# A change to a kernel

A Trainium2 kernel in Tile. Each change is traced through the code before it is run; then its result is given, and at the end why.

## The inputs

The reference program's inputs, by name, type and shape:

~~~text
x: float32 [16, 1024, 128]
adj: int32 [16, 1024, 1024]
L0_gnn_W: float32 [128, 128]
L0_gnn_a: float32 [256, 1]
L1_gnn_W: float32 [8, 128, 16]
L1_gnn_a: float32 [8, 32, 1]
L2_gnn_rel_weights: float32 [8, 128, 128]
L2_gnn_self_w: float32 [128, 128]
L2_gnn_self_b: float32 [128]
L2_gnn_ln_gamma: float32 [128]
L2_gnn_ln_beta: float32 [128]
L3_gnn_W: float32 [4, 128, 32]
~~~

## The kernel

This version passes the check below. Parts that the changes do not touch are left out, as marked.

~~~python
import math
from contextlib import ExitStack
import concourse.bass as bass
import concourse.tile as tile
from concourse import bass_isa, mybir
from concourse._compat import with_exitstack
from concourse.masks import make_identity
F32 = mybir.dt.float32
BF16 = mybir.dt.bfloat16
I32 = mybir.dt.int32
AF = mybir.ActivationFunctionType
ALU = mybir.AluOpType
AX = mybir.AxisListType
PSUM = bass.MemoryType.PSUM
P = 128
# ... lines 16 to 38 left out
class Step:
    def __init__(self, engine, us, due, emit, lag, mode):
        self.engine, self.us, self.due, self.emit, self.lag, self.mode = engine, us, due, emit, lag, mode
# ... lines 42 to 46 left out
class Plan:
# ... lines 48 to 51 left out
    WINDOW = {"DVE": 0.35, "SP": 1.64, "POOL": 24.06, "PE": 0.06, "ACT": 0.57}
# ... lines 53 to 62 left out
    def lent(self, pool, tile):
        buf, place = Buf(pool, "lent"), Place(tile)
        buf.place, place.holder = place, buf
        self.places[pool].append(place)
        return buf
    def user(self, pool, due, bufs, makers):
        self.users.setdefault(pool, []).append((due, bufs, makers))
    def step(self, engine, us, due, emit, reads=(), writes=(), lag=None, holds=(), floor=0.0, mode="full"):
        s = Step(engine, us, due, emit, self.LAG if lag is None else lag, mode)
        s.ready = floor
        for buf in holds:
            s.bufs.append(buf)
            buf.left += 1
        follows = set()
        for keys, writing in ((reads, False), (writes, True)):
            for key in keys:
                buf, part = key if isinstance(key, tuple) else (key, None)
                if buf not in s.bufs:
                    s.bufs.append(buf)
                    buf.left += 1
                buf.parts.setdefault(part, [None, []])
                for p, (writer, readers) in buf.parts.items():
                    if part is None or p is None or p == part:
                        if writer:
                            follows.add(writer)
                        if writing:
                            follows.update(readers)
        for keys, writing in ((reads, False), (writes, True)):
            for key in keys:
                buf, part = key if isinstance(key, tuple) else (key, None)
                if writing:
                    for p in list(buf.parts):
                        if part is None or p == part:
                            buf.parts[p] = [s, []]
                else:
                    buf.parts[part][1].append(s)
        if engine in ("ACT", "DVE") and any(buf.pool in self.scarce for buf in s.bufs):
            s.due -= self.URGENT
        follows.discard(s)
        s.waits = len(follows)
        for f in follows:
            f.next.append(s)
        self.steps.append(s)
        return s
    def start(self, s, now):
        t = max(s.ready, now)
        wanted = {}
        for buf in s.bufs:
            if buf.place is None:
                wanted[buf.pool] = wanted.get(buf.pool, 0) + 1
        for pool, count in wanted.items():
            if pool in self.turns and any(b.place is None and b not in s.bufs for b in self.turns[pool][:count]):
                return None
            free = sorted(p.free for p in self.places[pool] if p.holder is None)
# ... lines 117 to 120 left out
    def run(self):
        now = {}
        mode = None
        for pool, users in self.users.items():
            users.sort(key=lambda user: user[0])
            self.turns[pool] = [buf for _, bufs, _ in users for buf in bufs]
            for (_, _, earlier), (_, _, later) in zip(users, users[1:]):
                for s in later:
                    s.waits += len(earlier)
                for f in earlier:
                    f.next.extend(later)
        dues = sorted(self.steps, key=lambda s: -s.due)
        open_steps = {}
        for s in self.steps:
            now.setdefault(s.engine, 0.0)
            open_steps.setdefault(s.engine, [])
            if not s.waits:
                open_steps[s.engine].append(s)
        left = len(self.steps)
        while left:
# ... lines 141 to 144 left out
            for engine, steps in open_steps.items():
                starts = [(self.start(s, now[engine]), s) for s in steps if s.due <= limit]
                starts = [(t, s) for t, s in starts if t is not None]
                if starts:
                    first = min(t for t, _ in starts) + self.WINDOW.get(engine, 0.05)
                    t, s = min(
                        ((t, s) for t, s in starts if t <= first),
                        key=lambda x: x[1].due - self.SAME * (engine == "PE" and x[1].mode == mode),
                    )
                    if best is None or t < best[0]:
# ... lines 155 to 157 left out
            for buf in s.bufs:
                if buf.place is None:
                    buf.place = min((p for p in self.places[buf.pool] if p.holder is None), key=lambda p: p.free)
# ... lines 161 to 165 left out
            if s.engine == "PE":
# ... lines 167 to 169 left out
            for buf in s.bufs:
                buf.used = max(buf.used, end + s.lag + self.SLACK)
# ... lines 172 to 176 left out
            for n in s.next:
                n.ready = max(n.ready, end if n.engine == s.engine and s.lag <= self.LAG else end + s.lag + self.SLACK)
                n.waits -= 1
                if not n.waits:
                    open_steps[n.engine].append(n)
# ... lines 182 to 184 left out
def tile_binary(
# ... lines 186 to 189 left out
    adjT: bass.AP,
    w0: bass.AP,
    a0: bass.AP,
# ... lines 193 to 202 left out
):
    nc = tc.nc
    B, N, F = x.shape
    NB = N // P
    HB = NB // 2
    H1, _, D1 = w1.shape
    H3, _, D3 = w3.shape
    assert F == P and N == 2 * HALF and NB == 8
    assert (H1, D1, H3, D3) == (8, 16, 4, 32) and w0.shape[1] == P and w2.shape[1:] == (P, P)
    G1 = 4
    S3 = 1.0 / math.sqrt(D3)
    SLOT = 2 * P
    W1 = D1 + 1
    F8 = mybir.dt.float8e5
    PAD1 = 32 - W1
    const = ctx.enter_context(tc.tile_pool(name="bconst", bufs=1))
    dram = ctx.enter_context(tc.tile_pool(name="bdram", bufs=1, space=bass.MemoryType.DRAM))
    psum = ctx.enter_context(tc.tile_pool(name="bpsum", bufs=1, space=PSUM))
    wks = [psum.tile([P, 2 * HALF], F32, name=f"wk{n}") for n in range(2)]
    acc1_both = psum.tile([P, 2 * HALF], F32, name="acc1")
    acc1s = [acc1_both[:, n * HALF : (n + 1) * HALF] for n in range(2)]
    acc3s = [psum.tile([P, HALF], F32, name=f"acc3_{n}") for n in range(2)]
    ident = const.tile([P, P], F32, name="b_ident")
    far = const.tile([P, P], BF16, name="far")
    eps = const.tile([P, 1], F32, name="b_eps")
    nc.gpsimd.memset(eps, EPS)
    ones = const.tile([P, D3], F32, name="ones")
    nc.vector.memset(ones, 1.0)
    neg_one = const.tile([P, 1], F32, name="neg_one")
# ... lines 232 to 239 stand in the diff
    LATER3 = -23.76
    LATERX = 326.39
    sbuf = ctx.enter_context(tc.tile_pool(name="bsbuf", bufs=1))
    plan = Plan()
    def places(pool, count, shape, dtype=F32):
        tiles = [sbuf.tile(shape, dtype, name=f"{pool}_{n}") for n in range(count)]
        plan.pool(pool, tiles)
        return tiles
    def little(pool, shape):
        if pool not in plan.places:
            places(pool, 2, shape)
        return Buf(pool, pool)
    def constant(name, shape):
        plan.pool(name, [const.tile(shape, F32, name=name)])
        buf = Buf(name, name)
        buf.cols = shape[1]
        return buf
    w0c = constant("w0c", [P, P + 3])
# ... lines 258 to 261 left out
    identity, farther, heated, square_of = (Buf(name, name) for name in ("ident", "far", "warm", "square"))
    for buf, t in ((identity, ident), (farther, far), (heated, warm)):
# ... lines 264 to 294 left out
    step = plan.step
# ... lines 296 to 303 left out
    def transposes(pt, parts):
        for k, part in enumerate(parts):
            nc.tensor.transpose(pt[:, k * P : (k + 1) * P], part, ident)
    def products(xT, w, due, into, us, floor=0.0):
        out = Buf("wk", "products")
        cols = w.cols
        def emit():
            for k in range(HB):
                nc.tensor.matmul(
                    out.t[:, k * SLOT : k * SLOT + cols],
                    lhsT=xT.t[:, k * P : (k + 1) * P],
                    rhs=w.t,
                    start=True,
                    stop=True,
                )
        step("PE", us, due - 34.04, emit, [xT, w], [out], holds=[into], floor=floor)
        return out, lambda: out.t.rearrange("p (k c) -> p k c", c=SLOT)[:, :, :cols]
    def turned(x_nat, chunk, due):
        pt, xT = Buf("wk", "pt"), Buf("xTc", "xTc")
        step(
            "PE", 0.44, due - 36.91, lambda: transposes(pt.t, [x_nat.t[:, chunk * HB + k, :] for k in range(HB)]),
            [(x_nat, chunk), xT, identity], [pt],
# ... lines 326 to 334 stand in the diff
        step(
            "DVE", 0.62, due + 121.26, lambda: nc.vector.tensor_reduce(tot.t[:, ks], y.t[:, ks, :], AX.X, ALU.add),
            [(y, half)], [(tot, half)],
        )
    def layernorm(y, tot, due, rest=None, half=None):
        off, squared, rstd, shift = (little(n, [P, NB]) for n in ("off", "squared", "rstd", "shift"))
        junk = little("junk", [P, P])
        ks = slice(0, NB) if half is None else slice(half * HB, (half + 1) * HB)
        pairs = range(ks.start // 2, ks.stop // 2)
        tot_of = (tot, half)
        def minus_mean():
            if rest:
                nc.vector.scalar_tensor_tensor(
                    off.t, in0=tot.t, scalar=-1.0 / F, in1=rest.t, op0=ALU.mult, op1=ALU.add
                )
            else:
                nc.vector.tensor_scalar(off.t[:, ks], tot.t[:, ks], -1.0 / F, None, ALU.mult)
        step("DVE", 0.1, due - 286.59, minus_mean, [tot_of, rest] if rest else [tot_of], [off])
# ... lines 353 to 363 left out
        step(
            "ACT", 0.17, due - 218.79,
            lambda: nc.scalar.activation(about.t[:, ks], squared.t[:, ks], AF.Ln, bias=eps, scale=1.0 / F),
            [squared], [about],
        )
        step(
            "ACT", 0.17, due - 223.78,
            lambda: nc.scalar.activation(about.t[:, ks], about.t[:, ks], AF.Exp, scale=-0.5), [], [about],
        )
        step(
            "DVE", 0.1, due - 71.52,
            lambda: nc.vector.tensor_scalar(var.t[:, ks], squared.t[:, ks], -0.5 / F, -0.5 * EPS, ALU.mult, ALU.add),
# ... lines 376 to 378 left out
        def newton():
            y0, y1 = about.t[:, ks], rstd.t[:, ks]
            nc.vector.tensor_tensor(y1, y0, y0, ALU.mult)
            nc.vector.tensor_tensor(y1, y1, var.t[:, ks], ALU.mult)
            nc.vector.scalar_tensor_tensor(y1, in0=y1, scalar=1.5, in1=y0, op0=ALU.add, op1=ALU.mult)
            nc.vector.tensor_tensor(shift.t[:, ks], off.t[:, ks], y1, ALU.mult)
        step("DVE", 0.35, due - 364.11, newton, [about, var, off], [rstd, shift])
# ... lines 386 to 390 left out
        for pair in pairs:
            step("ACT", 0.77, due + pair - 6.48, lambda pair=pair: apply(pair), [shift, rstd], [(y, pair // 2)])
    def rows_everywhere(r, flat, count, due):
        pt, rT = Buf("wk", "pt"), Buf("rT", "rT")
        kept = Buf(f"rows{int(count > 1)}", "rows")
        step(
            "PE", 0.2, due + 127.52, lambda: nc.tensor.transpose(pt.t[: count * NB, :P], flat(r.t), ident), [r, rT, identity], [pt]
        )
        step("ACT", 0.2, due - 468.48, lambda: nc.scalar.copy(rT.t[: count * NB, :], pt.t[: count * NB, :P]), [pt], [rT])
        step(
            "SP", 0.5, due - 648.91,
            lambda: nc.sync.dma_start(
                out=kept.t.rearrange("h (k p) -> (h k) p", p=P), in_=rT.t[: count * NB, :]
            ),
            [rT], [kept], lag=2.5,
        )
        return kept
    def load(due, into, out, in_, part=None):
# ... lines 409 to 433 stand in the diff
            nc.vector.tensor_tensor(aw, a, w, ALU.mult)
            nc.vector.tensor_reduce(w0c.t[:, P : P + 2], aw, AX.X, ALU.add)
            nc.vector.memset(w0c.t[:, P + 2 :], -1.0 / F)
        step("DVE", 0.9, due - 158.18, joined0, [(t, 0)], [w0c, (t, 1)])
        due += 90
        u = Buf("z", "prep")
        load(due - 80.68, w1c, lambda: w1c.t[:, :P].rearrange("p (h o) -> p h o", h=H1), w1.rearrange("h f o -> f h o"), 0)
        load(due + 328.55, u, lambda: u.t[:, : 2 * P], a1.rearrange("h k o -> (h k o)").partition_broadcast(P), 0)
        def joined1():
            a = u.t[:, : 2 * P].rearrange("p (h k d) -> p h k d", h=H1, k=2)
            aw = u.t[:, 2 * P : 4 * P].rearrange("p (k h d) -> p k h d", k=2, h=H1)
            for k in range(2):
                nc.vector.tensor_tensor(
                    aw[:, k], a[:, :, k, :], w1c.t[:, :P].rearrange("p (h o) -> p h o", h=H1), ALU.mult
                )
            nc.vector.tensor_reduce(w1c.t[:, P:], aw.rearrange("p k h d -> p (k h) d"), AX.X, ALU.add)
        step("DVE", 1.1, due - 15.01, joined1, [(u, 0)], [w1c, (u, 1)])
        due += 60
        load(due - 286.56, w2c, lambda: w2c.t[:, P:], w2[1], 0)
        load(due + 16.85, u, lambda: u.t[:, 4 * P : 5 * P], self_w, 2)
        load(due - 510.79, rows["self_b"], lambda: rows["self_b"].t, self_b.partition_broadcast(P))
        pt = Buf("wk", "pt")
        step("PE", 0.2, due + 261.42, lambda: transposes(pt.t, [u.t[:, 4 * P : 5 * P]]), [(u, 2), identity], [pt])
        step("ACT", 0.2, due + 294.55, lambda: nc.scalar.copy(w2c.t[:, :P], pt.t[:, :P]), [pt], [(w2c, 1)])
# ... lines 458 to 466 stand in the diff
                )
        return emit
    graphs = [{} for _ in range(B)]
# ... lines 470 to 492 stand in the diff
                "ACT", 0.5, due - 43.48,
                lambda view=view, chunk=chunk: nc.scalar.copy(
                    hd.t[:, chunk * HB : (chunk + 1) * HB, : P + 2], view()[:, :, : P + 2]
                ),
                [ps], [hd],
            )
            step(
                "ACT", 0.12, due - 340.95,
                lambda view=view, chunk=chunk: nc.scalar.copy(
                    mean.t[:, chunk * HB : (chunk + 1) * HB, :], view()[:, :, P + 2 :]
                ),
                [ps], [(mean, chunk)],
            )
        top = little("top0", [P, 1])
# ... lines 507 to 512 stand in the diff
        step(
            "DVE", 0.15, due + 85.57,
            lambda: nc.vector.tensor_scalar(r.t, hd.t[:, :, P], most.t, 0.0, ALU.add, ALU.max), [hd, most], [r],
        )
        step(
            "DVE", 0.15, due - 408.04,
            lambda: nc.vector.tensor_scalar(rel.t, hd.t[:, :, P + 1], most.t, None, ALU.subtract), [hd, most], [rel],
        )
# ... lines 521 to 527 stand in the diff
            step(
                "SP", 2.0, due - 140.69,
                lambda: nc.sync.dma_start(out=R0.t, in_=kept.t.rearrange("h n -> (h n)").partition_broadcast(P)),
                [kept], [R0], lag=2.0,
            )
        step("ACT", 0.15, due + 63.59, lambda: nc.scalar.activation(q.t, rel.t, AF.Exp, scale=1.0 - SLOPE), [rel], [q])
        step("ACT", 0.15, due + 45.51, lambda: nc.scalar.activation(hd.t[:, :, P], rel.t, AF.Exp, scale=SLOPE), [rel], [hd])
        due += 4
        def scaled(pair):
            for k in (2 * pair, 2 * pair + 1):
                nc.scalar.activation(hd.t[:, k, :P], hd.t[:, k, :P], AF.Copy, scale=hd.t[:, k, P : P + 1])
        for pair in range(4):
            step("ACT", 0.6, due + pair + 176.49, lambda pair=pair: scaled(pair), [], [(hd, pair)])
        step("SP", 2.0, due + 191.1, lambda: nc.sync.dma_start(out=x0.t, in_=natural(x[b])), [], [x0], lag=2.5)
    def layer0(b, due):
        G = graphs[b]
        hd, R0, q, m = G["hd"], G["R0"], G["q0"], G["m"]
        y = G["x1"] = Buf("x1", f"x1_{b}")
        tot = little("tot", [P, NB])
        for half in range(2):
            cols = slice(half * HALF, (half + 1) * HALF)
            av, made = [Buf("acc1", f"av0_{n}") for n in range(2)], []
            def weights(j, z, cols=cols):
                nc.vector.scalar_tensor_tensor(
                    z.t[:, (j % 2) * HALF : (j % 2 + 1) * HALF],
                    in0=R0.t[:, cols],
                    scalar=q.t[:, j : j + 1],
                    in1=m[j].t[:, cols],
                    op0=ALU.max,
                    op1=ALU.mult,
                )
            def weighted(j, z, av=av):
                for k in range(HB):
                    at = (j % 2) * HALF + k * P
                    nc.tensor.matmul(
                        av[k // 2].t.rearrange("p (k c) -> p k c", k=2)[:, k % 2, : P + 1],
                        lhsT=z.t[:, at : at + P],
                        rhs=hd.t[:, j, : P + 1],
                        start=j == 0 and k % 2 == 0,
                        stop=j == NB - 1 and k % 2 == 1,
                        skip_group_check=True,
                    )
            for j in range(NB):
# ... lines 571 to 577 stand in the diff
                rd = little("rd0", [P, 2, 1])
                def share(n=n, rd=rd, half=half, av=av):
                    for k in range(2):
                        nc.scalar.activation(
                            y.t[:, half * HB + 2 * n + k, :],
                            av[n].t.rearrange("p (k c) -> p k c", k=2)[:, k, :P],
                            AF.Relu,
                            scale=rd.t[:, k, :],
                            accum_out=tot.t[:, half * HB + 2 * n + k : half * HB + 2 * n + k + 1],
                        )
                at = due + half * 10 + 10
                step(
                    "DVE", 0.1, at + 1.19,
                    lambda n=n, rd=rd, av=av: nc.vector.reciprocal(
                        rd.t, av[n].t.rearrange("p (k c) -> p k c", k=2)[:, :, P : P + 1]
                    ),
                    [av[n]], [rd],
                )
                step("ACT", 0.68, at - 73.44, share, [av[n], rd], [(y, half), (tot, 2 * half + n)])
            ks = slice(half * HB, (half + 1) * HB)
            step(
                "DVE", 0.6, at - 79.39,
                lambda ks=ks: nc.vector.tensor_tensor(y.t[:, ks, :], y.t[:, ks, :], G["x"].t[:, ks, :], ALU.add),
                [G["x"]], [(y, half)],
            )
        layernorm(y, tot, due + 83.53, G["mean"])
    def before1(b, due):
        G = graphs[b]
        x1 = G["x1"]
        hh = G["hh1"] = Buf("hh1", f"hh1_{b}")
# ... lines 608 to 610 left out
        for chunk in range(2):
            ks = slice(chunk * HB, (chunk + 1) * HB)
            xT = turned(x1, chunk, due + chunk + 27.45)
            ps, view = products(xT, w1c, due + chunk + 38.6, hh, 1.08)
            step(
                "ACT", 0.15, due + chunk - 22.3,
                lambda ks=ks, view=view: nc.scalar.copy(e.t[:, ks, :], view()[:, :, P:]), [ps], [(e, chunk)],
            )
            step(
                "ACT", 0.5, due + chunk + 109.45,
                lambda ks=ks, view=view: nc.scalar.copy(
                    heads()[:, ks, :, :D1], view()[:, :, :P].rearrange("p k (h o) -> p k h o", h=H1)
# ... lines 623 to 627 left out
        step(
            "DVE", 0.2, due - 4.92,
# ... lines 630 to 634 left out
        most = over_partitions(top, bass_isa.ReduceOp.max, [P, H1], due - 70.97)
        rel, q, r = little("rel1", [P, NB, H1]), little("q1", [P, NB, H1]), little("r1", [P, H1, NB])
        G["q1"] = q
        due += 3
        def rows():
            nc.vector.tensor_tensor(
                r.t,
                e.t[:, :, :H1].rearrange("p k h -> p h k"),
                most.t.unsqueeze(2).to_broadcast([P, H1, NB]),
# ... lines 644 to 646 left out
        step("DVE", 0.4, due + 21.99, rows, [e, most], [r])
        step("ACT", 0.2, due + 95.99, lambda: nc.scalar.activation(r.t, r.t, AF.Exp, scale=-(1.0 - SLOPE)), [], [r])
        kept = rows_everywhere(r, lambda t: t.rearrange("p h k -> p (h k)"), H1, due - 92.15)
        G["R"] = [Buf("R", f"R_{b}_{h}") for h in range(H1)]
        for h, R in enumerate(G["R"]):
            if b == 0 and h < G1:
                pt = Buf("wk", "pt")
                step("PE", 1.9, due + h + 356.06, row_by_products(lambda h=h: r.t[:, h, :], pt), [r, identity], [pt])
                step("ACT", 1.0, due + h + 205.6, lambda R=R, pt=pt: nc.scalar.copy(R.t, pt.t), [pt], [R])
                continue
            step(
                "SP", 1.7, due + 60 * (h // G1) + h + 131.27,
                lambda h=h, R=R: nc.sync.dma_start(out=R.t, in_=kept.t[h, :].partition_broadcast(P)),
                [kept], [R], lag=2.0, floor=75.0 if b == 0 else 0.0,
            )
        step(
            "DVE", 0.15, due - 161.27,
            lambda: nc.vector.tensor_tensor(
                rel.t, e.t[:, :, H1:], most.t.unsqueeze(1).to_broadcast([P, NB, H1]), ALU.subtract
            ),
            [e, most], [rel],
        )
        step("ACT", 0.2, due - 14.64, lambda: nc.scalar.activation(q.t, rel.t, AF.Exp, scale=1.0 - SLOPE), [rel], [q])
        step(
            "ACT", 0.2, due + 1.74, lambda: nc.scalar.activation(heads()[:, :, :, D1], rel.t, AF.Exp, scale=SLOPE), [rel], [hh]
        )
        step(
            "DVE", 1.14, due + 226.73,
# ... lines 675 to 682 left out
    def layer1(b, due, span):
        G = graphs[b]
        hh, q, m = G["hh1"], G["q1"], G["m"]
        x2 = G["x2"] = Buf("x2", f"x2_{b}")
        for g in range(2):
            av = [Buf("acc1", f"av1_{half}") for half in range(2)]
            made = []
            def weights(j, c, z, g=g):
                h = g * G1 + c
                nc.vector.scalar_tensor_tensor(
                    z.t, in0=G["R"][h].t, scalar=q.t[:, j, h : h + 1], in1=m[j].t, op0=ALU.max, op1=ALU.mult
# ... lines 694 to 704 left out
            for j in range(NB):
                at = due + span * (g * NB + j) / (2 * NB)
                zs = [Buf("z", f"z1_{j}_{c}") for c in range(G1)]
                for c, z in enumerate(zs):
                    made.append(
                        step(
                            "DVE", 1.195, at + span * c / (2 * NB * G1) + 66.99,
                            lambda j=j, c=c, z=z, f=weights: f(j, c, z), [G["R"][g * G1 + c], q, m[j]], [z],
                        )
                    )
                for half in range(2):
                    step(
                        "PE", 0.87, at + LATER1 - 10.17,
# ... lines 718 to 720 left out
            plan.user("acc1", 129 * b + 99 + 55.5 * g, av, made)
# ... lines 722 to 731 left out
            step(
                "PE", 0.93, at - 88.26,
# ... lines 734 to 737 left out
            step(
                "DVE", 0.36, at - 39.6,
                lambda pn=pn, rd=rd: nc.vector.reciprocal(rd.t, pn()[:, :, :, D1 : D1 + 1]), [pt], [rd],
            )
            step(
                "DVE", 0.6, at - 244.24,
# ... lines 744 to 751 left out
    def last1(b, due):
        G = graphs[b]
        o, x1, e = G["x2"], G["x1"], Buf("short", "e")
        step(
            "ACT", 1.0, due + 28.01, lambda: nc.scalar.activation(e.t, o.t.rearrange("p k f -> p (k f)"), AF.Exp), [o], [e]
        )
        step(
            "DVE", 1.26, due - 39.21,
# ... lines 760 to 762 left out
        step(
            "DVE", 1.26, due - 155.99,
# ... lines 765 to 768 left out
        for half in range(2):
            sums(o, half, tot, due - 191.65)
        layernorm(o, tot, due + 60.81)
    def layer2(b, due):
        G = graphs[b]
        x2, m = G["x2"], G["m"]
        total = G["x3"] = Buf("x3", f"x3_{b}")
        y2 = Buf("y2", "y2")
        first, second, third = slice(0, P), slice(P + 2, 2 * P + 2), slice(2 * P + 2, 3 * P + 2)
        for chunk in range(2):
            ks = slice(chunk * HB, (chunk + 1) * HB)
# ... lines 780 to 783 left out
            step(
                "ACT", 0.47, at + 18.23, lambda ks=ks, view=view: nc.scalar.copy(y2.t[:, ks, first], view()[:, :, P:]),
                [ps], [(y2, chunk)],
            )
            step(
                "DVE", 0.6, at - 15.9,
                lambda ks=ks, view=view, rest=rest: nc.vector.tensor_tensor(
                    rest.t, view()[:, :, P:], y2.t[:, ks, first], ALU.subtract
# ... lines 792 to 794 left out
            step(
                "DVE", 0.6, at - 142.69,
                lambda ks=ks, view=view: nc.vector.tensor_tensor(
                    total.t[:, ks, :], view()[:, :, :P], rows["self_b"].t.unsqueeze(1).to_broadcast([P, HB, P]), ALU.add
# ... lines 799 to 801 left out
            step(
                "ACT", 0.52, at + 31.29, lambda ks=ks, rest=rest: nc.scalar.copy(y2.t[:, ks, second], rest.t),
                [rest], [(y2, chunk)],
            )
            step(
                "DVE", 0.6, at - 158.63,
                lambda ks=ks, rest=rest: nc.vector.tensor_tensor(
                    y2.t[:, ks, third], rest.t, y2.t[:, ks, second], ALU.subtract
# ... lines 810 to 814 left out
        for half in range(2):
            ps = Buf("wk", "av2")
            def summed(k, half=half, ps=ps):
                rows_i = slice((half * HB + k) * P, (half * HB + k + 1) * P)
                for j in range(NB):
                    for n, part in enumerate((slice(0, P + 1), second, third)):
# ... lines 821 to 828 left out
            for k in range(HB):
                step("PE", 1.39, due + 8 * half + 2 * k + 118.74, lambda k=k, f=summed: f(k), [*m, y2], [ps])
# ... lines 831 to 848 left out
            step("DVE", 1.5, at + 612.73, means, [ps], [rd, (total, half), (tot, half)])
# ... lines 850 to 852 left out
        step(
            "DVE", 1.25, due - 254.77,
# ... lines 855 to 859 left out
        step(
            "DVE", 1.25, due - 187.25,
# ... lines 862 to 866 left out
        step(
            "DVE", 1.26, due + 6.03,
# ... lines 869 to 874 left out
        for half in range(2):
            sums(total, half, tot, due - 199.35)
        layernorm(total, tot, due - 27.48)
    def before3(b, due):
        G = graphs[b]
        x3 = G["x3"]
        hhs = G["hh3"] = [Buf("hh3", f"hh3_{b}_{n}") for n in range(2)]
        whTs = G["whT"] = [Buf("whT", f"whT_{b}_{n}") for n in range(2)]
        turns = G["turn"] = [Buf("turn", f"turn_{b}_{n}") for n in range(2)]
        for chunk in range(2):
            xT, ps = turned(x3, chunk, due + chunk - 31.97), Buf("wk", "h3")
            hh, whT, turn = hhs[chunk], whTs[chunk], turns[chunk]
            step(
                "PE", 0.91, due + chunk - 191.44,
# ... lines 889 to 895 left out
            def turned_groups(h, turn=turn, whT=whT):
                rows_h = slice(h * D3, (h + 1) * D3)
                into, of = blocks_of(turn.t[rows_h, :]), blocks_of(whT.t[rows_h, :])
                nc.scalar.copy(into[:, :, h * D3 :], of[:, :, : P - h * D3])
                if h:
                    nc.scalar.copy(into[:, :, : h * D3], of[:, :, P - h * D3 :])
# ... lines 902 to 904 left out
            step(
                "PE", 0.44, due + chunk - 758.58,
                lambda turn=turn, pt=pt: transposes(pt.t, [turn.t[:, k * P : (k + 1) * P] for k in range(HB)]),
                [turn], [pt],
            )
            step(
                "ACT", 0.6, due + chunk + 9.75,
                lambda hh=hh, pt=pt: nc.scalar.copy(hh.t.rearrange("p k c -> p (k c)"), pt.t[:, :HALF]),
                [pt], [hh],
            )
        due += 5
        sq, norms, bound = Buf("short", "sq"), little("norms", [P, NB * H3]), little("bound", [P, 1])
        low = G["low"] = little("low", [P, 1])
        def squared():
            for n, hh in enumerate(hhs):
                nc.scalar.activation(
                    sq.t[:, n * HALF : (n + 1) * HALF], hh.t.rearrange("p k c -> p (k c)"), AF.Square
                )
        step("ACT", 1.08, due - 314.6, squared, hhs, [sq])
        def largest():
# ... lines 925 to 931 stand in the diff
        step("DVE", 0.25, due + 199.39, lowered, [most], [low])
    def layer3(b, due, span):
        G = graphs[b]
        x3, m, whTs, turns, low, hhs = G["x3"], G["m"], G["whT"], G["turn"], G["low"], G["hh3"]
        tot = little("tot", [P, NB])
        gaps = []
        for half in range(2):
            cols = slice(half * HALF, (half + 1) * HALF)
            av = [Buf("acc3", f"av3_{g}") for g in range(2)]
            late = (b, half) >= (B - 2, 0)
            def missing(j, gap, half=half, cols=cols):
                at = b * NB * 2 + (j if b == B - 1 else j * 2 + half)
                nc.scalar.activation(
                    gap.t, m[j].t if b == B - 1 else m[j].t[:, cols], AF.Square, bias=neg_one, accum_out=squares[:, at : at + 1], saturate=False
                )
            def scores(j, gap, sc, whT=whTs[half], cols=cols):
                for h in range(H3):
                    for r in range(4):
# ... lines 950 to 969 left out
            def weighted(j, g, z, av=av):
                for h in range(2):
                    at = D3 * (2 * g + h)
                    for n, lhsT in enumerate((hhs[j // HB].t[:, j % HB, at : at + D3], ones)):
# ... lines 974 to 990 left out
            def totals(j, zs, av=av):
                for h in range(H3):
                    nc.tensor.matmul(
                        av[1].t[32 * h : 32 * h + 32, :],
                        lhsT=ones,
# ... lines 996 to 999 left out
            for j in range(NB):
# ... lines 1001 to 1007 left out
                else:
                    if half == 0:
                        gaps.append(Buf("z", "gap"))
                        gaps[j].view = wide_gap
                    gap = gaps[j]
                if b < B - 1:
                    step(
                        "ACT", 0.68, at + 170.14, lambda j=j, gap=gap, f=missing: f(j, gap), [m[j]], [gap], floor=60.0 + 100 * b
                    )
                elif half == 0:
                    step("ACT", 1.15, at + 316.25, lambda j=j, gap=gap, f=missing: f(j, gap), [m[j], G["x2"]], [gap])
                step(
                    "PE", 1.31, at + 8.96, lambda j=j, gap=gap, sc=sc, f=scores: f(j, gap, sc),
                    [gap, whTs[half], turns[j // HB], low, farther], sc, mode="rows",
                )
                for g in (0, 1):
                    step(
                        "ACT", 1.0, at - 4.05,
                        lambda g=g, sc=sc, zs=zs: nc.scalar.activation(
                            zs[g].t.rearrange("p h n -> p (h n)"), sc[g].t, AF.Exp, bias=low.t, scale=S3
# ... lines 1028 to 1030 left out
                for g in () if late else (0, 1):
                    step(
                        "PE", 0.87, at + LATER3 + 98.07, lambda j=j, g=g, z=zs[g], f=weighted: f(j, g, z),
# ... lines 1034 to 1037 left out
                step(
                    "PE", 0.87, at + LATERX - 249.17, lambda j=j, zs=zs, f=values: f(j, zs),
# ... lines 1040 to 1044 left out
                for z, into in zip(zs, even):
                    step(
                        "DVE", 1.22, at + LATERX + 11.51,
                        lambda z=z, into=into: nc.vector.tensor_tensor(into.t, into.t, z.t, ALU.add), [z], [into],
                    )
                step(
                    "PE", 0.87, at + LATERX + 134.28, lambda j=j, zs=even, f=totals: f(j, zs),
# ... lines 1052 to 1062 left out
            step(
                "PE", 0.93, at - 97.63,
# ... lines 1065 to 1086 left out
            step("DVE", 1.07, at + 17.34, share, [pt], [rd, o])
            ks = slice(half * HB, (half + 1) * HB)
            step(
                "DVE", 0.72, at + 26.67,
                lambda ks=ks, o=o: nc.vector.tensor_tensor(x3.t[:, ks, :], x3.t[:, ks, :], o.t, ALU.add),
# ... lines 1092 to 1094 left out
            if b == B - 1:
                layernorm(x3, tot, at + 24.43, half=half)
                step(
                    "SP", 1.0, at + 293.93,
                    lambda ks=ks: nc.sync.dma_start(out=natural(out[b])[:, ks, :], in_=x3.t[:, ks, :]),
                    [(x3, half)], [], lag=2.5,
                )
        if b < B - 1:
            layernorm(x3, tot, due + span + 101.31)
            step(
                "SP", 2.0, due + span - 151.53, lambda: nc.sync.dma_start(out=natural(out[b]), in_=x3.t), [x3], [], lag=2.5
# ... lines 1106 to 1108 left out
    weights(-173.55)
    for b in range(B):
        at = b * PERIOD
# ... lines 1112 to 1128 left out
    nc.gpsimd.partition_all_reduce(more, more, P, bass_isa.ReduceOp.add)
    nc.vector.tensor_scalar(wrong, more, 0.5, 0.0, ALU.is_le, ALU.is_equal)
@with_exitstack
def tile_general(
# ... lines 1133 to 1135 left out
    adjT: bass.AP,
    w0: bass.AP,
    a0: bass.AP,
# ... lines 1139 to 1147 left out
):
    nc = tc.nc
    B, N, F = x.shape
    NB = N // P
    HB = NB // 2
    H1, _, D1 = w1.shape
    H3, _, D3 = w3.shape
    R = w2.shape[0]
    assert F == P and N == 2 * HALF and NB == 8
    assert (H1, D1, H3, D3) == (8, 16, 4, 32) and w0.shape[1] == P and w2.shape[1:] == (P, P)
    G1 = 4
    S3 = 1.0 / math.sqrt(D3)
    const = ctx.enter_context(tc.tile_pool(name="const", bufs=1))
# ... lines 1161 to 1168 left out
    ident = const.tile([P, P], F32, name="ident")
    make_identity(nc, ident)
# ... lines 1171 to 1173 left out
    nc.sync.dma_start(out=w0_sb, in_=w0)
# ... lines 1175 to 1181 left out
    for name, row in (("b", self_b), ("gamma", gamma), ("beta", beta)):
        rows[name] = const.tile([P, P], F32, name=f"{name}_bc")
        nc.sync.dma_start(out=rows[name], in_=row.partition_broadcast(P))
# ... lines 1185 to 1187 left out
    with tc.tile_pool(name="prep", bufs=1) as prep:
# ... lines 1189 to 1191 left out
        nc.tensor.transpose(pt[:, :P], sw, ident)
        nc.vector.tensor_copy(self_wT, pt[:, :P])
        a0_bc = prep.tile([P, 2, P], F32, name="a0_bc")
        nc.sync.dma_start(
            out=a0_bc.rearrange("p k u -> p (k u)"),
            in_=a0.rearrange("k o -> (k o)").partition_broadcast(P),
# ... lines 1198 to 1202 left out
        nc.sync.dma_start(
            out=a1_bc.rearrange("p h k d -> p (h k d)"),
            in_=a1.rearrange("h k o -> (h k o)").partition_broadcast(P),
# ... lines 1206 to 1218 left out
    def transposed(pool, x_nat, name, **where):
        pt = psum2(f"pt_{name}")
        for k in range(NB):
            nc.tensor.transpose(pt[:, k * P : (k + 1) * P], x_nat[:, k, :], ident)
        xT = pool.tile([P, N], F32, **({"tag": "xT"} | where), name=f"xT_{name}")
# ... lines 1224 to 1232 left out
    def few_columns(pool, xT, w, cols, tag):
# ... lines 1234 to 1242 left out
        got = pool.tile([P, NB, cols], F32, tag=f"few{cols}", name=f"few_{tag}")
        nc.vector.tensor_copy(got.rearrange("p k c -> p (k c)"), ps[:, : NB * cols])
        return got
# ... lines 1246 to 1251 left out
    def over_partitions(pool, v, op, tag):
        got = pool.tile(list(v.shape), F32, tag=f"all{v.shape[1]}", name=f"all_{tag}")
        nc.gpsimd.partition_all_reduce(got, v, P, op)
        return got
    def layernorm(pool, small, y, tag, out_tag="nat"):
# ... lines 1257 to 1264 left out
        got = pool.tile([P, NB, P], F32, tag=out_tag, name=f"ln_{tag}")
        for k in range(NB):
            nc.vector.tensor_scalar(
                got[:, k, :], y[:, k, :], mv[:, k, 0:1], rstd[:, k : k + 1], ALU.subtract, ALU.mult
            )
        return got
    x1_hbm = []
    with (
# ... lines 1273 to 1275 left out
        tc.tile_pool(name="sm0", bufs=2) as small,
    ):
        def layer0(b):
# ... lines 1279 to 1281 left out
            for j in range(NB):
                a = adj_pool.tile([P, N], I32, tag="adj", name=f"adj0_{b}_{j}")
                nc.sync.dma_start(out=a, in_=adjT[b, j * P : (j + 1) * P, :])
                adj.append(a)
# ... lines 1286 to 1289 left out
            tmax = over_partitions(small, tmax, bass_isa.ReduceOp.max, f"t0_{b}")
# ... lines 1291 to 1293 left out
            nc.scalar.activation(q, rel, AF.Exp, scale=1.0 - SLOPE)
            d = small.tile([P, NB], F32, tag="d", name=f"d_{b}")
            nc.scalar.activation(d, rel, AF.Exp, scale=SLOPE)
# ... lines 1297 to 1299 left out
            nc.scalar.activation(r, r, AF.Exp, scale=-(1.0 - SLOPE))
# ... lines 1301 to 1336 left out
            x1_hbm.append(kept)
# ... lines 1338 to 1341 left out
        nc.gpsimd.partition_all_reduce(cmax, top, P, bass_isa.ReduceOp.max)
# ... lines 1343 to 1347 left out
    small = ctx.enter_context(tc.tile_pool(name="sm", bufs=2))
    def lowered(bound, tag):
        low = small.tile([P, 1], F32, tag=f"low{tag[0]}", name=f"low_{tag}")
        nc.vector.tensor_scalar(low, bound, -1.0, EXP_ROOM, ALU.mult, ALU.add)
        nc.vector.tensor_scalar(low, low, 0.0, None, ALU.min)
        return low
    def back(av, tag):
        pt = psum2(f"pb_{tag}")
        for g, ps in enumerate(av):
            oT = sb.tile([P, HALF], F32, tag="oT", name=f"oT_{tag}_{g}")
            nc.scalar.copy(oT, ps)
            for k in range(HB):
                at = (g * HB + k) * P
                nc.tensor.transpose(pt[:, at : at + P], oT[:, k * P : (k + 1) * P], ident)
        return blocks(pt)
    def layer1(b, got):
        x1 = nat1.tile([P, NB, P], F32, tag="nat", name=f"x1in_{b}")
        nc.sync.dma_start(out=x1, in_=natural(x1_hbm[b]))
        xT = transposed(sb, x1, f"1_{b}", tag="xT1", bufs=1)
# ... lines 1367 to 1369 left out
        top = over_partitions(small, top, bass_isa.ReduceOp.max, f"e1_{b}")
        both = small.tile([P, H1], F32, tag="both", name=f"both_{b}")
        nc.vector.tensor_tensor(both, top[:, :H1], top[:, H1:], ALU.add)
        bound = small.tile([P, 1], F32, tag="bound1", name=f"bound1_{b}")
        nc.vector.tensor_reduce(bound, both, AX.X, ALU.max)
        low = lowered(bound, f"1_{b}")
# ... lines 1376 to 1381 left out
        for half in range(2):
            cols = slice(half * HALF, (half + 1) * HALF)
            e_i = []
            for g in range(2):
# ... lines 1386 to 1397 left out
                e_i.append(eg)
# ... lines 1399 to 1410 left out
            for j in range(NB):
                a = adj_pool.tile([P, HALF], I32, tag="adj", name=f"adj_{b}_{half}_{j}")
                nc.sync.dma_start(out=a, in_=adjT[b, j * P : (j + 1) * P, cols])
# ... lines 1414 to 1416 left out
                nc.scalar.activation(tw, tw, AF.Exp)
                for g in range(2):
# ... lines 1419 to 1432 left out
                    nc.scalar.activation(z, z, AF.Exp, bias=low)
# ... lines 1434 to 1460 left out
        nc.scalar.activation(m, m, AF.Exp)
# ... lines 1462 to 1464 left out
        got["x2"], got["kind"] = layernorm(nat, small, m, f"1_{b}"), kind
    def layer2(b, x2, kind, got):
        xT = transposed(sb, x2, f"2_{b}")
# ... lines 1468 to 1488 left out
        def add_means(r, half, parts, mask):
            for k0 in range(0, HB, 2):
                ps = psum1(acc_pool, f"av2_{b}_{r}_{half}_{k0}").rearrange("p (k c) -> p k c", k=2)
                for k in range(2):
                    rows_i = slice((k0 + k) * P, (k0 + k + 1) * P)
                    steps = [(j, n) for j in range(NB) for n in ((0, 1, 2) if j == 0 else (1, 2, 0))]
                    for at, (j, n) in enumerate(steps):
                        part = parts[n][:, j, :]
                        nc.tensor.matmul(
                            ps[:, k, : part.shape[1]],
# ... lines 1499 to 1525 left out
        got["x3"] = layernorm(nat, small, n, f"2b_{b}")
        yield
    def layer3(b, x3, kind):
        xT = transposed(sb, x3, f"3_{b}")
# ... lines 1530 to 1538 left out
        bound = small.tile([P, 1], F32, tag="bound3", name=f"bound3_{b}")
        nc.vector.tensor_reduce(bound, norms, AX.X, ALU.max)
        bound = over_partitions(small, bound, bass_isa.ReduceOp.max, f"3_{b}")
        nc.vector.tensor_scalar(bound, bound, S3, None, ALU.mult)
        low = lowered(bound, f"3_{b}")
# ... lines 1544 to 1546 left out
        for half in range(2):
# ... lines 1548 to 1560 left out
            for j in range(NB):
                z = zp.tile([P, H3, HALF], F32, tag="z", name=f"z3_{b}_{half}_{j}")
                for g in range(2):
# ... lines 1564 to 1573 left out
                    nc.scalar.activation(
                        z[:, 2 * g : 2 * g + 2, :].rearrange("p h n -> p (h n)"), sc, AF.Exp, bias=low, scale=S3
# ... lines 1576 to 1603 left out
    def layers23(b, got):
        yield from layer2(b, got["x2"], got["kind"], got)
        yield from layer3(b, got["x3"], got["kind"])
    def in_turn(*works):
        works = list(works)
        while works:
            works = [w for w in works if next(w, works) is not works]
    graphs = [{} for _ in range(B)]
    in_turn(layer1(0, graphs[0]))
    for b in range(B):
        next_1 = [layer1(b + 1, graphs[b + 1])] if b + 1 < B else []
        in_turn(*next_1, layers23(b, graphs[b]))
@with_exitstack
def tile_adj_resnorm(ctx: ExitStack, tc: tile.TileContext, x, adjT, *weights_and_out, xT):
# ... lines 1618 to 1620 left out
    tile_binary(tc, x, xT, adjT, *weights_and_out, wrong)
    other = nc.values_load(wrong[0:1, 0:1], min_val=0, max_val=1)
    with tc.If(other > 0):
        tile_general(tc, x, adjT, *weights_and_out)
# ... lines 1625 to 1638 left out
def kernel(**inputs):
# ... lines 1640 to 1644 left out
    def given(name, a):
        a = np.ascontiguousarray(a)
        arrays[f"in_{name}_dram"] = a
        return nc.dram_tensor(f"in_{name}_dram", a.shape, mybir.dt.from_np(a.dtype), kind="ExternalInput").ap()
    for name in _INS:
        a = np.asarray(inputs[name])
        args.append(given(name, a.transpose(0, 2, 1) if name == "adj" else a))
    x = np.asarray(inputs["x"])
    xT = given("xT", x.transpose(0, 2, 1))
    args.append(nc.dram_tensor("out_dram", x.shape, F32, kind="ExternalOutput").ap())
# ... lines 1655 to 1658 left out
~~~

## The check

Each version is built for the chip and then run in the instruction-level simulator with its race detector on. The run must end, and the outputs must be finite and agree with the reference within bounds. A version can fail by a data race, a semaphore race, a deadlock, NaN or inf, wrong values, a read of memory that it has not written, or a refusal by the build. The simulator fills memory that was never written with NaN and refuses most reads of bytes that still belong to an earlier tile. Tile gives a tile its slot at its first write; tiles of one tag take their slots in the order in which the code first writes them, while other ready work may be reordered; a deadlock over slots is found when the kernel is built.

## Change 1, to the kernel above

~~~diff
--- before.py
+++ after.py
@@ -232,8 +232,6 @@
     nc.gpsimd.memset(neg_one, -1.0)
     warm = const.tile([P, 1], F32, name="warm")
     nc.gpsimd.memset(warm, 0.0)
-    nc.scalar.preload_act_table_set("natural_log_exp_and_others")
-    nc.scalar.activation(warm, warm, AF.Exp)
     squares = const.tile([P, B * NB * 2 - NB], F32, name="squares")
     degrees = const.tile([P, B * NB, 1], F32, name="degrees")
     LATER1 = 97.64
@@ -326,9 +324,9 @@
         )
         step("ACT", 0.47, due - 26.74, lambda: nc.scalar.copy(xT.t, pt.t[:, :HALF]), [pt], [xT])
         return xT
-    def over_partitions(v, op, shape, due):
+    def over_partitions(v, op, shape, due, op_us=None):
         got = little(f"all{shape[1]}", shape)
-        step("POOL", 1.6, due - 324.65, lambda: nc.gpsimd.partition_all_reduce(got.t, v.t, P, op), [v, heated], [got], lag=0.6)
+        step("POOL", 0.6 if op_us is None else op_us, due - 324.65, lambda: nc.gpsimd.partition_all_reduce(got.t, v.t, P, op), [v, heated], [got], lag=0.6)
         return got
     def sums(y, half, tot, due):
         ks = slice(half * HB, (half + 1) * HB)
@@ -409,25 +407,33 @@
         step("SP", 0.45, due - 100.67, lambda: nc.sync.dma_start(out=out(), in_=in_), [], [(into, part)], lag=3.0)
     def constants(due):
         none = Buf("z", "none")
-        step("DVE", 0.1, due + 60.44, lambda: nc.vector.memset(none.t[:, :P], 0.0), [], [none])
-        step("SP", 0.45, due + 212.96, lambda: nc.sync.dma_start(out=square_of.t, in_=none.t[:, :P]), [none], [square_of], lag=2.5)
-        step(
-            "SP", 0.45, due - 227.01,
-            lambda: nc.sync.dma_start(
-                out=square_of.t.rearrange("p q -> (p q)")[:: P + 1].rearrange("(p c) -> p c", c=1), in_=ones[:, :1]
-            ),
-            [], [square_of], lag=2.5,
-        )
-        step("SP", 0.45, due + 293.76, lambda: nc.sync.dma_start(out=ident, in_=square_of.t), [square_of], [identity], lag=2.5)
+        step("DVE", 0.2, due - 1000, lambda: nc.vector.memset(none.t[:, :P], 0.0), [], [none])
+        for n, (out_, in_) in enumerate(
+            (
+                (lambda: square_of.t, lambda: none.t[:, :P]),
+                (lambda: square_of.t.rearrange("p q -> (p q)")[:: P + 1].rearrange("(p c) -> p c", c=1), lambda: ones[:, :1]),
+                (lambda: ident, lambda: square_of.t),
+            )
+        ):
+            step(
+                "ACT", 0.1, due - 1000,
+                lambda out_=out_, in_=in_: nc.scalar.dma_start(out=out_(), in_=in_()),
+                [none] if n == 0 else [square_of] if n == 2 else [], [square_of] if n < 2 else [identity], lag=2.5,
+            )
+            if n == 0:
+                def table():
+                    nc.scalar.preload_act_table_set("natural_log_exp_and_others")
+                    nc.scalar.activation(warm, warm, AF.Exp)
+                step("ACT", 1.5, due - 1000, table, [], [heated])
         step("DVE", 0.2, due - 102.58, lambda: nc.vector.tensor_scalar(far, ident, -FAR, None, ALU.mult), [identity], [farther])
         step(
-            "POOL", 7.0, due - 105.92, lambda: nc.gpsimd.partition_all_reduce(warm, warm, P, bass_isa.ReduceOp.add),
+            "POOL", 0.5, due - 1000, lambda: nc.gpsimd.partition_all_reduce(warm, warm, P, bass_isa.ReduceOp.add),
             [], [heated],
         )
     def weights(due):
         t = Buf("z", "prep")
-        load(due - 95.5, w0c, lambda: w0c.t[:, :P], w0, 0)
-        load(due - 40.48, t, lambda: t.t[:, : 2 * P], a0.rearrange("k o -> (k o)").partition_broadcast(P), 0)
+        load(due - 1900, w0c, lambda: w0c.t[:, :P], w0, 0)
+        load(due - 1800, t, lambda: t.t[:, : 2 * P], a0.rearrange("k o -> (k o)").partition_broadcast(P), 0)
         def joined0():
             w = w0c.t[:, :P].unsqueeze(1).to_broadcast([P, 2, P])
             a, aw = (t.t[:, n : n + 2 * P].rearrange("p (k u) -> p k u", k=2) for n in (0, 2 * P))
@@ -458,9 +464,9 @@
         load(due + 178.09, w3c, lambda: w3c.t.rearrange("p (h d) -> p h d", h=H3), w3.rearrange("h f d -> f h d"))
         for name, row in (("gamma", gamma), ("beta", beta)):
             load(due - 72.19, rows[name], lambda name=name: rows[name].t, row.partition_broadcast(P))
-    def row_by_products(r, into):
+    def row_by_products(r, into, ks=range(NB)):
         def emit():
-            for k in range(NB):
+            for k in ks:
                 nc.tensor.matmul(
                     into.t[:, k * P : (k + 1) * P], lhsT=r()[:, k : k + 1].to_broadcast([P, P]), rhs=ident,
                     start=True, stop=True,
@@ -470,23 +476,30 @@
     def before0(b, due):
         G = graphs[b]
         G["m"] = [Buf("m", f"m_{b}_{j}") for j in range(NB)]
-        for j, m in enumerate(G["m"]):
-            step(
-                "POOL", 0.55, due - 60 + 5 * j + 336.05,
-                lambda m=m, j=j: nc.gpsimd.dma_start(out=m.t, in_=adjT[b, j * P : (j + 1) * P, :]),
-                [], [m], lag=5.2 + j if b == 0 else 5.0, floor=0.0 if b < 2 else 124 * b - 110 + 5 * j,
-            )
+        def masks(js, due, after):
+            for j in js:
+                m = G["m"][j]
+                step(
+                    "POOL", 0.55, due - 60 + 5 * j + 336.05,
+                    lambda m=m, j=j: nc.gpsimd.dma_start(out=m.t, in_=adjT[b, j * P : (j + 1) * P, :]),
+                    after, [m], lag=(5.0 + j if j < 4 else 1.6 + 1.05 * j) if b == 0 else 8.0 + 1.05 * j if b == 1 else 5.6,
+                    floor=0.0 if b < 2 else 124 * b - 110 + 5 * j,
+                )
+        if b == 1:
+            masks(range(NB), due + 40, [G["after"]])
+        else:
+            masks(range(3) if b == 0 else range(NB), due, [])
         x0 = G["x"] = Buf("x0", f"x0_{b}")
         hd = G["hd"] = Buf("hd", f"hd_{b}")
         mean = G["mean"] = little("mean", [P, NB, 1])
         for chunk in range(2):
             xT = Buf("xT0", "xT0")
             step(
-                "SP", 0.45, due + 50.23,
+                "SP", 0.45, due + 50.23 - 1000 * (b == 0),
                 lambda xT=xT, chunk=chunk: nc.sync.dma_start(
                     out=xT.t, in_=xT_in[b, :, chunk * HALF : (chunk + 1) * HALF]
                 ),
-                [], [xT], lag=2.5,
+                [], [xT], lag=3.5,
             )
             ps, view = products(xT, w0c, due + 75.48, hd, 1.2, 0.0 if b < 2 else 118 * b - 130)
             step(
@@ -507,6 +520,10 @@
         due += 4
         step("DVE", 0.1, due - 113.37, lambda: nc.vector.tensor_reduce(top.t, hd.t[:, :, P + 1], AX.X, ALU.max), [hd], [top])
         most = over_partitions(top, bass_isa.ReduceOp.max, [P, 1], due + 45.24)
+        if b == 0:
+            masks(range(4, NB), due - 8, [most])
+            for later in graphs[1:2]:
+                later["after"] = most
         rel, r, q = little("rel0", [P, NB]), little("r0", [P, NB]), little("q0", [P, NB])
         G["q0"] = q
         due += 4
@@ -521,7 +538,10 @@
         step("ACT", 0.15, due + 12.68, lambda: nc.scalar.activation(r.t, r.t, AF.Exp, scale=-(1.0 - SLOPE)), [], [r])
         if b == 0:
             R0 = G["R0"] = Buf("wk", "R0_0")
-            step("PE", 2.0, due - 320.62, row_by_products(lambda: r.t, R0), [r, identity], [R0])
+            for half in range(2):
+                step(
+                    "PE", 1.0, due - 320.62 + half, row_by_products(lambda: r.t, R0, range(half * HB, half * HB + HB)), [r, identity], [(R0, half)]
+                )
         else:
             kept = rows_everywhere(r, lambda t: t, 1, due - 505.36)
             R0 = G["R0"] = Buf("R", f"R0_{b}")
@@ -571,7 +591,7 @@
                 if j % 2 == 0:
                     z = Buf("z", f"z0_{half}_{j}")
                 at = due + half * 10 + j
-                made.append(step("DVE", 0.66, at + 241.57, lambda j=j, z=z, f=weights: f(j, z), [R0, q, m[j]], [(z, j % 2)]))
+                made.append(step("DVE", 0.66, at + 241.57, lambda j=j, z=z, f=weights: f(j, z), [(R0, half), q, m[j]], [(z, j % 2)]))
                 step("PE", 0.89, at + 48.41, lambda j=j, z=z, f=weighted: f(j, z), [(z, j % 2), (hd, j // 2)], av)
             plan.user("acc1", (25 if b == 1 else 129 * b) + half * 10, av, made)
             for n in range(2):
@@ -925,7 +945,7 @@
             nc.vector.tensor_reduce(norms.t, sq.t.rearrange("p (n d) -> p n d", d=D3), AX.X, ALU.add)
             nc.vector.tensor_reduce(bound.t, norms.t, AX.X, ALU.max)
         step("DVE", 1.35, due - 187.46, largest, [sq], [norms, bound])
-        most = over_partitions(bound, bass_isa.ReduceOp.max, [P, 1], due + 112.69)
+        most = over_partitions(bound, bass_isa.ReduceOp.max, [P, 1], due + 112.69, 1.4)
         def lowered():
             nc.vector.tensor_scalar(low.t, most.t, -S3, EXP_ROOM, ALU.mult, ALU.add)
             nc.vector.tensor_scalar(low.t, low.t, 0.0, None, ALU.min)
~~~

### Trace

1. The hunks, in the diff's order.
 - Setup: the table preload and `activation(warm, warm, AF.Exp)` leave the prologue.
 - `over_partitions`: new `op_us`; the planned time is 0.6, or 1.4 for layer 3.
 - `constants`: memset of `none` replanned; three DMAs (`square_of` twice, then `ident`) move from SP to ACT; the table load becomes a plan step writing `heated`; POOL estimate lowered.
 - `weights`: two dues change.
 - `row_by_products`: new `ks`.
 - `before0`: adjacency loads go through `masks(js, due, after)`, called with different arguments for b = 0, b = 1 and the rest; xT lag and due change.
 - `before0` after `most`: a second `masks` call for b = 0, and `graphs[1]["after"]`.
 - R0 for b = 0: two PE steps writing `(R0, 0)` and `(R0, 1)`.
 - `layer0`: the weights step reads `(R0, half)`.
 - `before3`: passes 1.4.

2. Setup and table. Does anything read `warm` before it is written? `nc.gpsimd.memset(warm, 0.0)` stays in the prologue. The `table` step writes `[heated]`, and the POOL all-reduce also writes `[heated]`, so the plan makes the second follow the first (`follows.add(writer)`). Both instructions touch the tile `warm`, and Tile tracks that dependency in emission order. The preload itself is now emitted after the first ACT DMA. Any other ACT step that the plan might place earlier would only run with a table that the build must supply; the Trainium skill says that a back-end pass puts a load before each activation that needs one. No data is lost here.

3. Constants. First trip: `square_of.t` is written from `none.t[:, :P]`, reading `[none]`, whose writer is the memset. Second trip: the diagonal `[:: P + 1]` of 128*128 elements, 128 of them, is written from `ones[:, :1]`; it writes `[square_of]`, so it follows trip 0. `ones` is memset by `nc.vector.memset(ones, 1.0)` in the prologue. Third trip: `ident` reads `[square_of]` and writes `[identity]`, after trip 1. Is the same queue relied on for order between these DMAs? The skill says that two DMAs on one queue are not ordered, so a completion wait is needed. Tile emits that wait, because trip 1 overwrites trip 0's bytes and trip 2 reads them. All three are plain fp32 copies, as in the SP version, and the skill puts plain DMAs issued from ACT on HWDGE, so the engine is legal. The lambdas bind `out_` and `in_` as defaults. Closed by the `[square_of]` keys.

4. `op_us` and the dues. These change only `us` and `due`, which the planner uses to order emission. Step dependencies come from keys, so data order does not rest on them.

5. R0. With `ks = range(half * HB, half * HB + HB)`, half 0 gives k = 0..3, columns 0..511, and half 1 gives k = 4..7, columns 512..1023. A `wk` tile is `[P, 2 * HALF]` fp32; with N = 2 * HALF = 1024 that is 4 KiB, two banks, one per half. Each matmul writes 128 columns with `start=True, stop=True`, so nothing accumulates and the clearing of has_written bits does no harm. DVE then reads `R0.t[:, cols]` with `cols` of the same half. Does the part key find its writer? For b = 0, `(R0, half)` matches `p == part`. For b > 0 the DMA writes the key None; the reader's loop has `p is None`, so it follows that writer, and `buf.parts[part]` was made by `setdefault`. The DVE instruction has one PSUM input (R0), the other being `m` in SBUF, within the one-PSUM-input rule. Closed.

6. Masks. The old loop wrote every tile: `for j, m in enumerate(G["m"])`, j = 0..7. Which j does the new code write for each b?
 - b = 1: `masks(range(NB), due + 40, [G["after"]])`, j = 0..7.
 - b ≥ 2: `range(NB)`, j = 0..7.
 - b = 0, first call: `masks(range(3) if b == 0 else range(NB), due, [])`, j = 0, 1, 2.
 - b = 0, second call: `masks(range(4, NB), due - 8, [most])`, j = 4, 5, 6, 7.
 The union for b = 0 is {0, 1, 2, 4, 5, 6, 7}: seven loads for eight buffers. No call loads j = 3.

7. Might another line write `m[3]` of graph 0? In the passing code the loop in `before0` was the maker of these rows and wrote all eight. The printed later uses are reads: `in1=m[j].t[:, cols]` in `layer0`, `in1=m[j].t` in `layer1`, `m[j].t` in `missing`, `[*m, y2]` in `layer2`. The diff adds no other write, and the lag expression `5.0 + j if j < 4` shows that the first batch was meant to cover j = 3.

8. What happens at the reader? In `layer0(0)`, half 0, the trips j = 0, 1, 2 read loaded tiles. At j = 3 the step has reads `[(R0, half), q, m[j]]`. In `step`, `buf.parts.setdefault(part, [None, []])` gives a writer of None, so no dependency is added and nothing in the planner objects. In `run`, `if buf.place is None: buf.place = min(... key=lambda p: p.free)` hands the buffer a free place at whichever reader comes first. No emitted instruction fills that place with adjacency row block 3 of graph 0.

9. Which bytes lie there? The number of `m` places stands in left-out lines. The smallest `p.free` favours a place never used. Graph 0 takes seven and graph 1 eight; graph 2's masks have floor 124*2 - 110 = 138, so they come late. With sixteen places an untouched one is left, and the first access to its tile is a read with no write before it. With fewer places, the place would hold an earlier buffer's data, or the plan could find none. The first case is a read of never-written SBUF; such bytes are NaN in the simulator, and a tile gets its slot only at its first write.

10. Remaining places. `G["after"]` for b = 1 is set in `before0(0)` by `later["after"] = most`, and the loop over b runs 0 first if `before0` is called in order; those calls are in left-out lines. The `after` reads only delay the DMAs and hold one `all1` place longer. The mask DMA is still issued from `nc.gpsimd`, which the skill requires for a cast, if one is made.

11. Weighing. The missing load of j = 3 for b = 0 is certain on every schedule, and `layer0(0)` meets it at its fourth trip or earlier in another reader. The reader takes a tile that nothing has written. NaN in the output (E) or a stop in the plan or build (D, H) are other faces of it, but the plain one is a read of unwritten memory. The other hunks close. The forecast is a failure by G.

Verdict before the run: it reads memory that it has not written, or goes out of bounds (chance of passing: 3 in 100).

### Result

The version read memory that it had not written, or went out of bounds.

~~~text
RuntimeError: Attempt to read data for sbuf tensor m_12_107 (id: 34) accessed memory that's uninitialized
~~~

## Trying a fix

Step 6 found this: for b = 0 the calls `masks(range(3) ...)` and `masks(range(4, NB), ...)` skip j = 3. By `name=f"{pool}_{n}"`, `m_12` is likely place 12 of pool `m`, the untouched place of step 9. The first range must end at 4.

~~~diff
--- before.py
+++ after.py
@@ -489,5 +489,5 @@
             masks(range(NB), due + 40, [G["after"]])
         else:
-            masks(range(3) if b == 0 else range(NB), due, [])
+            masks(range(4) if b == 0 else range(NB), due, [])
         x0 = G["x"] = Buf("x0", f"x0_{b}")
         hd = G["hd"] = Buf("hd", f"hd_{b}")
~~~

With `range(4)` the two calls for b = 0 load j = 0..3 and 4..7, each once, so every reader of graph 0's `m` buffers follows a DMA that fills its tile. The ranges for the other graphs already cover all eight. The load count returns to that of the passing kernel, so no place beyond its need is taken. What remains is the new emission order and the moved ACT DMAs, whose faults the early stop could have hidden. Chance of passing: 93 in 100.

The patched version passed the check.

The pass confirms that one missing load was the whole failure and that no second fault that this check finds hid behind the early stop; the patched version was not run on a chip. The patch cures the fault: it adds the absent DMA, no extra order, and gives up nothing of the change. Starting the second range at 3 would also load j = 3, only after `most`; that version was not run. The other hunks passed together and were not tested alone.

## Why change 1 failed

The rule comes from the check: a DVE instruction such as `layer0`'s weights step may read in SBUF only bytes that an earlier instruction wrote. The plan follows writers that it knows and does not ask whether one exists. Before the change, the single loop `for j, m in enumerate(G["m"])` protected these lines, since it gave every buffer that it walked its own load.

A chip would meet the fault too: by the code, row block 3 of graph 0's mask would be whatever bytes SBUF held. Whether the branch `tc.If(other > 0)` would then replace the output is not run.

The trace in hindsight. Step 6 decided it by forming the union of the two calls; step 8 showed why the planner lets the reader through. The recount agrees: 3 + 4 = 7 for graph 0, 8 for graph 1, and 124*2 - 110 = 138. The patched version makes it 4 + 4 = 8 for graph 0.

Two claims go further than the printed code. The first is step 2's "The preload itself is now emitted after the first ACT DMA". The `table` step is created after that DMA step, but no key links them, and the DMA waits for the memset while `table` waits for nothing, so the plan may emit `table` first.

Step 9 left the place count open because those lines are left out; the message settles that the tile held bytes never written, and if its index is the place number, there are at least 13 places. Its sentence "With fewer places, the place would hold an earlier buffer's data, or the plan could find none" is too strong: it assumes that all fifteen loads of graphs 0 and 1 take places before the reader does, and nothing printed shows that order.

To carry over. When one loop of loads is split into several calls with different ranges, form the union of the ranges for each case and compare it with the buffers that later steps read. In a planner like this one, a read without a writer adds no dependency and raises no objection.
